# PE front stage of the edge loop: index spreading into PSUM and the hand-off of edge-attribute tiles to the transposes

A Trainium2 kernel in raw Bass, reviewed for correctness before it was run.

## The reference

~~~python
import numpy as np
import jax
import jax.numpy as jnp
def _softmax(x, axis=-1):
    return jax.nn.softmax(x, axis=axis)
def _gelu(x):
    return jax.nn.gelu(x, approximate=True)
def _silu(x):
    return jax.nn.silu(x)
def _sigmoid(x):
    return jax.nn.sigmoid(x)
def _layernorm(x, axis=-1, eps=1e-05):
    m = jnp.mean(x, axis=axis, keepdims=True)
    v = jnp.var(x, axis=axis, keepdims=True)
    return (x - m) / jnp.sqrt(v + eps)
def _scatter_add(tgt, idx, src, axis=0):
    return tgt.at[idx].add(src)
def _segment_sum(src, seg, n):
    return jax.ops.segment_sum(src, seg, n)
kernel_name = 'mk_gnn_resnorm_d1_gnn_r8_1a9384'
def setup_inputs(seed: int=0):
    np.random.seed(seed)
    _w = jnp.asarray
    def _rec_inputs():
        import jax
        import jax.numpy as jnp
        _gk = jax.random.key(seed)
        x = -0.0006008 + 1.001 * jax.random.normal(jax.random.fold_in(_gk, 1), (6250, 128), jnp.float32)
        _s = jax.random.randint(jax.random.fold_in(_gk, 2), (50000,), 0, 6250, jnp.int32)
        _d = jax.random.randint(jax.random.fold_in(_gk, 3), (50000,), 0, 6250, jnp.int32)
        _loop = jnp.arange(6250, dtype=jnp.int32)
        src = jnp.concatenate([_s, _d, _loop])
        dst = jnp.concatenate([_d, _s, _loop])
        _o = jnp.argsort(dst, stable=True)
        src = src[_o]
        dst = dst[_o]
        edge_attr_128 = 0.000167468 + 1.0002 * jax.random.normal(jax.random.fold_in(_gk, 11), (106250, 128), jnp.float32)
        return (x, src, dst, edge_attr_128)
    x, src, dst, edge_attr_128 = _rec_inputs()
    def _L0_gnn_setup():
        import jax, jax.numpy as jnp
        import numpy as np
        N_NODES = 2500
        N_EDGES = 40000
        D = 128
        LN_EPS = 1e-05
        key = jax.random.key(seed)
        k1, k2, k3, k4 = jax.random.split(key, 4)
        x = jax.random.normal(k1, (N_NODES, D), dtype=jnp.float32)
        edge_index = jax.random.randint(k2, (2, N_EDGES), 0, N_NODES, dtype=jnp.int64)
        edge_attr = jax.random.normal(k3, (N_EDGES, D), dtype=jnp.float32)
        W = jax.random.normal(k4, (3 * D, D), dtype=jnp.float32) / np.sqrt(3 * D)
        b = jnp.zeros((D,), dtype=jnp.float32)
        gamma = jnp.ones((D,), dtype=jnp.float32)
        beta = jnp.zeros((D,), dtype=jnp.float32)
        return {'x': x, 'edge_index': edge_index, 'edge_attr': edge_attr, 'W': W, 'b': b, 'gamma': gamma, 'beta': beta}
    _L0_gnn_all = _L0_gnn_setup()
    _L0_gnn_in = {k: v for k, v in _L0_gnn_all.items() if k in ('W', 'b', 'gamma', 'beta')}
    del _L0_gnn_all
    return {'x': x, 'src': src, 'dst': dst, 'edge_attr_128': edge_attr_128, 'L0_gnn_W': _L0_gnn_in['W'], 'L0_gnn_b': _L0_gnn_in['b'], 'L0_gnn_gamma': _L0_gnn_in['gamma'], 'L0_gnn_beta': _L0_gnn_in['beta']}
def reference(x, src, dst, edge_attr_128, L0_gnn_W, L0_gnn_b, L0_gnn_gamma, L0_gnn_beta):
    import jax
    import jax.numpy as jnp
    def _L0_gnn_ref(x, edge_index, edge_attr, W, b, gamma, beta):
        import jax, jax.numpy as jnp
        import numpy as np
        N_NODES = 2500
        N_EDGES = 40000
        D = 128
        LN_EPS = 1e-05
        row, col = (edge_index[0], edge_index[1])
        msg_in = jnp.concatenate([x[row], x[col], edge_attr], axis=-1)
        h = msg_in @ W + b
        mu = jnp.mean(h, axis=-1, keepdims=True)
        var = jnp.mean(jnp.square(h - mu), axis=-1, keepdims=True)
        h = (h - mu) * jax.lax.rsqrt(var + LN_EPS) * gamma + beta
        msg = jax.nn.relu(h)
        out = jax.ops.segment_sum(msg, row, num_segments=x.shape[0])
        return out
    edge_index = jnp.stack([src, dst])
    x = _layernorm(x + _L0_gnn_ref(x, edge_index, edge_attr_128, L0_gnn_W, L0_gnn_b, L0_gnn_gamma, L0_gnn_beta), axis=-1)
    return x
_drawn_inputs = setup_inputs
def setup_inputs(seed=0):
    import zlib
    import numpy as np
    out = dict(_drawn_inputs(seed))
    spreads = {'L0_gnn_b': (0.0, 0.1), 'L0_gnn_gamma': (1.0, 0.2), 'L0_gnn_beta': (0.0, 0.1)}
    factors = {}
    for name, (base, spread) in spreads.items():
        noise = np.random.default_rng([zlib.crc32(name.encode()), seed]).standard_normal(out[name].shape)
        drawn = base * np.exp(spread * noise) if base else spread * noise
        out[name] = jnp.asarray(drawn.astype(out[name].dtype))
    for name, factor in factors.items():
        out[name] = (out[name] * factor).astype(out[name].dtype)
    return out
~~~

## The kernel before

This version failed with a data race:

~~~text
RaceCondition: Single-core race (core 0)
READ(ea) without proper synchronization with prior op WRITE(ea) that updates ea_in0 to 16, but this READ only waited on ea_in0 >= 0. The prior op is SDMA packets on HWDGE queue of SP (qSPDynamicHW) engines 0,1,2,3,4,5,6,7,8,9,10,11,12,13,14,15 (#29 on engine 0).
Prior Instruction I-90 :  SP DMACopy wait:S[windows_ready]>=1 out=[dt.float32@ea_set:[[1024, 128], [1, 512]]] in=[dt.float32@in_edge_attr_set:[[512, 128], [1, 512]]] queue=qSPDynamicHW mode=Copy oob_is_err=True cce_op=AluOpType.bypass single_packet=False ant_dge_precooked=True  update:S[ea_in0]+=16
Current Instruction I-1860 :  PE Matmult wait:S[prep_ready]>=7 out=[dt.float32@pT_set:[[512, 128], [1, 128]]] in=[dt.float32@con_set:[[134, 128], [1, 128]], dt.float32@ea_set:[[1024, 128], [1, 128]]] start_tensor_calc=True stop_tensor_calc=True is_transpose=True tile_size=(128, 128) tile_position=(0, 0) 
~~~

~~~python
from contextlib import ExitStack
import concourse.bass as bass
from concourse import mybir
ALU = mybir.AluOpType
ACT = mybir.ActivationFunctionType
AX = mybir.AxisListType
F32 = mybir.dt.float32
BF16 = mybir.dt.bfloat16
I32 = mybir.dt.int32
P = 128
D = 128
TILES = 4
GROUP = TILES * P
EPS = 1e-5
ACCS = TILES
C_ID, C_POW, C_THR, C_IOTA, C_DUMP, C_END = 0, P, P + 2, P + 4, P + 5, P + 6
def shapes(nodes, edges):
    rows = -(-nodes // P)
    pairs = -(-edges // (2 * GROUP))
    return rows, pairs
def constants(nodes):
    import numpy as np
    c = np.zeros((P, C_END), np.float32)
    c[:, C_ID:C_ID + P] = np.eye(P)
    p = np.arange(P)
    low = p < P // 2
    c[:, C_POW] = np.where(low, 4.0 ** (p - 32.0), 0)
    c[:, C_POW + 1] = np.where(low, 0, 4.0 ** (p - 96.0))
    c[:, C_THR] = np.where(low, 2 * 4.0 ** (p - 32.0), 3e38)
    c[:, C_THR + 1] = np.where(low, 2.0 ** -100, 2 * 4.0 ** (p - 96.0))
    c[:, C_IOTA] = p
    c[:, C_DUMP] = shapes(nodes, P)[0] * P + p
    return c
def gnn_kernel(nc, x, src, dst, edge, W, b, gamma, beta, consts, out):
    N, E = x.shape[0], edge.shape[0]
    R, PAIRS = shapes(N, E)
    NPAD = P * R
    AROWS = NPAD + P
    WIN_MAX = NPAD - P
    FULLP, LASTR = N // R, N % R
    LASTE = E - (PAIRS - 1) * 2 * GROUP
    TAIL = LASTE - GROUP
    assert 0 < TAIL <= GROUP and PAIRS > 2 and PAIRS <= P
    RW = R * D
    HALF = FULLP // 16 * 16
    CH = 7
    assert R % CH == 0 and R // CH == 7
    CHUNKS = R // CH
    xa_rows = nc.dram_tensor("xa_rows", [NPAD, D], F32, kind="Internal").ap()
    xb_rows = nc.dram_tensor("xb_rows", [NPAD, D], F32, kind="Internal").ap()
    acc = [nc.dram_tensor(f"acc{k}", [AROWS, D], F32, kind="Internal").ap() for k in range(ACCS)]
    with ExitStack() as ctx:
        def sb(name, shape, dt=F32):
            return ctx.enter_context(nc.sbuf_tensor(name, shape, dt))
        def ps(name, shape, dt=F32):
            return ctx.enter_context(nc.psum_tensor(name, shape, dt))
        def sem(name):
            return ctx.enter_context(nc.semaphore(name))
        back = sb("back", [P, ACCS, RW])
        zeros = back[:, 0, 0:AROWS // P // 2 * D]
        x_now = back[:, 1, 0:2 * CH * D].rearrange("p (s j d) -> p s j d", s=2, d=D)
        tables = back[:, 2, 0:4 * CH * D].rearrange("p (s n j d) -> p s n j d", s=2, n=2, d=D)
        con = sb("con", [P, C_END])
        ident_h = sb("ident_h", [P, P], BF16)
        ones = sb("ones", [P, P])
        w = sb("w", [P, 3, D])
        wmean = sb("wmean", [P, 4])
        bias2 = sb("bias2", [P, 2, D])
        gamma_b = sb("gamma_b", [P, D])
        beta_b = sb("beta_b", [P, D])
        eps = sb("eps", [P, 1])
        ids_i = sb("ids_i", [P, 2, 2 * GROUP], I32)
        ids_f = sb("ids_f", [P, 2, 2 * GROUP])
        low_i = sb("low_i", [P, 2, 2 * GROUP], I32)
        low_h = sb("low_h", [P, 2, 2 * GROUP], BF16)
        high_h = sb("high_h", [P, 2, 2 * GROUP], BF16)
        src_f = sb("src_f", [P, PAIRS, 2, TILES])
        src_i = sb("src_i", [P, PAIRS, 2, TILES], I32)
        dst_i = sb("dst_i", [P, PAIRS, 2, TILES], I32)
        to_dump = sb("to_dump", [P, PAIRS, 2, TILES])
        span = sb("span", [P, 4, 2])
        diag = sb("diag", [P, 3, 2, P])
        win_f = sb("win_f", [P, PAIRS, 2])
        win_i = sb("win_i", [P, 2, 2, PAIRS], I32)
        xT = sb("xT", [P, 2, TILES, P])
        ea = sb("ea", [P, 2, TILES, D])
        eaT = sb("eaT", [P, 2, TILES, P])
        window = sb("window", [P, 2, D])
        same = sb("same", [P, 2, TILES, P])
        hot = sb("hot", [P, 2, TILES, P])
        gat = sb("gat", [P, 2, TILES, D])
        squared = sb("squared", [P, 2, TILES, D], BF16)
        squares = sb("squares", [P, 2, TILES])
        std = sb("std", [P, 2, TILES])
        rstd = sb("rstd", [P, 2, TILES])
        msg = sb("msg", [P, 2, TILES, D])
        summed = sb("summed", [P, 2, TILES, D])
        over = sb("over", [P, TILES, 2])
        dup = sb("dup", [P, TILES])
        shift = sb("shift", [P, TILES])
        src_now = [sb(f"src_now{s}", [P, TILES], I32) for s in range(2)]
        dst_now = [sb(f"dst_now{s}", [P, TILES], I32) for s in range(2)]
        row_now = [sb(f"row_now{s}", [P, TILES], I32) for s in range(2)]
        stats = sb("stats", [P, R, 6])
        moments = sb("moments", [P, R, 2])
        sdev = sb("sdev", [P, R])
        rdev = sb("rdev", [P, R])
        offset = sb("offset", [P, R])
        result = sb("result", [P, 2, CH, D])
        pT = ps("pT", [P, TILES, P])
        pS = ps("pS", [P, GROUP])
        pD = ps("pD", [P, GROUP])
        pH = [ps(f"pH{s}", [P, TILES, D]) for s in range(2)]
        pM = ps("pM", [P, TILES, D])
        pW = ps("pW", [P, TILES, 2])
        ident = con[:, C_ID:C_ID + P]
        con_in = sem("con_in")
        small_in = sem("small_in")
        x_in = [sem(f"x_in{s}") for s in range(2)]
        ids_in = sem("ids_in")
        pads_set = sem("pads_set")
        dve_step = sem("dve_step")
        prep_ready = sem("prep_ready")
        prep_pe = sem("prep_pe")
        windows_ready = sem("windows_ready")
        zeros_set = sem("zeros_set")
        x_turned = sem("x_turned")
        xT_copied = sem("xT_copied")
        node_done = [sem(f"node_done{i}") for i in range(4)]
        node_kept = [sem(f"node_kept{i}") for i in range(4)]
        tables_out = [sem(f"tables_out{s}") for s in range(2)]
        acc_set = sem("acc_set")
        ea_in = [sem(f"ea_in{s}") for s in range(2)]
        window_in = [sem(f"window_in{s}") for s in range(2)]
        gat_in = [sem(f"gat_in{s}") for s in range(2)]
        outside_in = sem("outside_in")
        settled = sem("settled")
        acc_added = [sem(f"acc_added{k}") for k in range(ACCS)]
        gather_go = sem("gather_go")
        scatter_go = sem("scatter_go")
        ids_ready = sem("ids_ready")
        ea_turned = sem("ea_turned")
        eaT_copied = sem("eaT_copied")
        src_spread = sem("src_spread")
        dst_spread = sem("dst_spread")
        same_built = sem("same_built")
        hot_built = sem("hot_built")
        weighed = sem("weighed")
        over_found = sem("over_found")
        dup_found = sem("dup_found")
        shift_found = sem("shift_found")
        rows_ready = sem("rows_ready")
        h_ready = sem("h_ready")
        squares_done = sem("squares_done")
        std_ready = sem("std_ready")
        rstd_ready = sem("rstd_ready")
        scaled = sem("scaled")
        z_ready = sem("z_ready")
        msg_ready = sem("msg_ready")
        combined = sem("combined")
        summed_ready = sem("summed_ready")
        back_in = [sem(f"back_in{c}") for c in range(CHUNKS)]
        half_sum = sem("half_sum")
        fin_var = sem("fin_var")
        fin_std = sem("fin_std")
        fin_scale = sem("fin_scale")
        fin_done = sem("fin_done")
        stored = [sem(f"stored{s}") for s in range(2)]
        def past(at, n):
            return not isinstance(at, int) or at >= n
        def run_pairs(eng, step):
            for s in range(2):
                step(0, s)
            with eng.Fori(1, PAIRS - 1) as q:
                for s in range(2):
                    step(q, s)
            for s in range(2):
                step(PAIRS - 1, s)
        def after(q, s):
            if s == 0:
                return q, 1
            if isinstance(q, int) and q == PAIRS - 1:
                return None
            return q + 1, 0
        def before(q, s):
            if s == 1:
                return q, 0
            if isinstance(q, int) and q == 0:
                return None
            return q - 1, 1
        def run_chunks(eng, step):
            step(0, 0)
            step(1, 1)
            with eng.Fori(1, CHUNKS // 2) as i:
                step(2 * i, 0)
                step(2 * i + 1, 1)
            step(CHUNKS - 1, 0)
        BATCHES = ((0, TILES), (TILES, CH))
        BANKS = ((0, 2), (2, 4), (4, 6), (6, 7))
        node_bank = (pS[:], pD[:], pM[:].rearrange("p k d -> p (k d)"), pT[:].rearrange("p k j -> p (k j)"))
        block = ctx.enter_context(nc.Block())
        @block.sync
        def _(sp):
            sp.dma_start(con[:], consts).then_inc(con_in, 16)
            sp.dma_start(w[:], W.rearrange("(c k) n -> k c n", k=P)).then_inc(small_in, 16)
            for row, to in ((b, bias2[:, 0, :]), (gamma, gamma_b[:]), (beta, beta_b[:])):
                sp.dma_start(to, row.rearrange("(a d) -> a d", a=1).to_broadcast([P, D])).then_inc(small_in, 16)
            x_full = x[0:FULLP * R, :].rearrange("(p j) d -> p j d", j=R)
            def load_x(c):
                slot, j0 = c % 2, c * CH
                if c >= 2:
                    sp.wait_ge(x_turned, 2 * (c - 1))
                last = min(LASTR - j0, CH)
                sp.dma_start(x_now[0:HALF, slot, :, :], x_full[0:HALF, j0:j0 + CH, :]
                             ).then_inc(x_in[slot], 16 if last > 0 else 32)
                sp.dma_start(x_now[HALF:FULLP, slot, :, :], x_full[HALF:FULLP, j0:j0 + CH, :]).then_inc(x_in[slot], 16)
                if last > 0:
                    sp.dma_start(x_now[FULLP:P, slot, 0:last, :],
                                 x[FULLP * R + j0:FULLP * R + j0 + last, :].rearrange("(p j) d -> p j d", p=P - FULLP)
                                 ).then_inc(x_in[slot], 16)
            load_x(0)
            load_x(1)
            sp.wait_ge(pads_set, 1)
            full = PAIRS - 1
            for n, ids in enumerate((src, dst)):
                for a, z in ((0, full // 16 * 16), (full // 16 * 16, full)):
                    sp.dma_start(ids_i[a:z, n, :], ids[a * 2 * GROUP:z * 2 * GROUP].rearrange("(p e) -> p e", e=2 * GROUP)
                                 ).then_inc(ids_in, 16)
                sp.dma_start(ids_i[full:full + 1, n, 0:LASTE],
                             ids[full * 2 * GROUP:E].rearrange("(p e) -> p e", p=1)).then_inc(ids_in, 16)
            for c in range(2, CHUNKS):
                load_x(c)
            sp.wait_ge(tables_out[0], 32 * (CHUNKS - CHUNKS // 2))
            sp.wait_ge(tables_out[1], 32 * (CHUNKS // 2))
            sp.wait_ge(windows_ready, 1)
            def step(q, s):
                g = 2 * q + s
                if past(g, 2):
                    sp.wait_ge(ea_turned, g - 1)
                if isinstance(q, int) and g == 2 * PAIRS - 1:
                    at, pt = g * GROUP, TAIL // TILES
                    sp.dma_start(ea[0:pt, s, :, :], edge[at:at + pt * TILES, :].rearrange("(p k) d -> p k d", k=TILES)
                                 ).then_inc(ea_in[s], 16)
                    if TAIL % TILES:
                        sp.dma_start(ea[pt:pt + 1, s, 0:TAIL % TILES, :],
                                     edge[at + pt * TILES:E, :].rearrange("(p k) d -> p k d", p=1)).then_inc(ea_in[s], 16)
                else:
                    sp.dma_start(ea[:, s, :, :], edge[bass.ds(g * GROUP, GROUP), :].rearrange("(p k) d -> p k d", k=TILES)
                                 ).then_inc(ea_in[s], 16)
                if past(g, 2):
                    sp.wait_ge(h_ready, g - 1)
                start = sp.value_load(win_i[0:1, 0, s, bass.ds(q, 1)], min_val=0, max_val=WIN_MAX)
                sp.dma_start(window[:, s, :], xb_rows[bass.ds(start, P), :]).then_inc(window_in[s], 16)
            run_pairs(sp, step)
            for k in range(ACCS):
                sp.wait_ge(acc_added[k], 16 * 2 * PAIRS)
            for c in range(CHUNKS):
                for k in range(ACCS):
                    sp.dma_start(back[:, k, c * CH * D:(c + 1) * CH * D],
                                 acc[k][0:NPAD, :].rearrange("(p j) d -> p j d", p=P)[:, c * CH:(c + 1) * CH, :]
                                 .rearrange("p j d -> p (j d)")).then_inc(back_in[c], 16)
            out_full = out[0:FULLP * R, :].rearrange("(p j) d -> p j d", j=R)
            for c in range(CHUNKS):
                slot, j0 = c % 2, c * CH
                last = min(LASTR - j0, CH)
                sp.wait_ge(fin_done, c + 1)
                sp.dma_start(out_full[0:HALF, j0:j0 + CH, :], result[0:HALF, slot, :, :]
                             ).then_inc(stored[slot], 16 if last > 0 else 32)
                sp.dma_start(out_full[HALF:FULLP, j0:j0 + CH, :], result[HALF:FULLP, slot, :, :]).then_inc(stored[slot], 16)
                if last > 0:
                    sp.dma_start(out[FULLP * R + j0:FULLP * R + j0 + last, :].rearrange("(p j) d -> p j d", p=P - FULLP),
                                 result[FULLP:P, slot, 0:last, :]).then_inc(stored[slot], 16)
            sp.wait_ge(stored[0], 48 * (CHUNKS - CHUNKS // 2))
            sp.wait_ge(stored[1], 48 * (CHUNKS // 2))
        @block.gpsimd
        def _(pool):
            pool.memset(ids_i[:, 0, :], NPAD - 1)
            pool.memset(ids_i[:, 1, :], N - 1).then_inc(pads_set, 1)
            def store_tables(c, slot):
                for i in range(4):
                    pool.wait_ge(node_kept[i], c + 1)
                for n, t in enumerate((xa_rows, xb_rows)):
                    pool.dma_start(t.rearrange("(p j) d -> p j d", p=P)[:, bass.ds(c * CH, CH), :], tables[:, slot, n, :, :]
                                   ).then_inc(tables_out[slot], 16)
            run_chunks(pool, store_tables)
            pool.wait_ge(tables_out[0], 32 * (CHUNKS - CHUNKS // 2))
            pool.wait_ge(tables_out[1], 32 * (CHUNKS // 2))
            outside_count = pool.alloc_register("outside_count")
            pool.reg_mov(outside_count, 0)
            def gather(q, s):
                g = 2 * q + s
                pool.wait_ge(ids_ready, g + 1)
                if past(g, 2):
                    pool.wait_ge(h_ready, g - 1)
                pool.sem_inc(gather_go, 1)
                for k in range(TILES):
                    pool.indirect_dma_start(gat[:, s, k, :], None, xa_rows,
                                            bass.IndirectOffsetOnAxis(ap=src_now[s][:, k:k + 1], axis=0)
                                            ).then_inc(gat_in[s], 16)
                outside = pool.value_load(win_i[0:1, 1, s, bass.ds(q, 1)], min_val=0, max_val=1)
                with pool.If(outside):
                    pool.wait_ge(gat_in[s], 16 * TILES * (q + 1))
                    pool.sem_inc(gather_go, 1)
                    for k in range(TILES):
                        pool.indirect_dma_start(gat[:, s, k, :], None, xb_rows,
                                                bass.IndirectOffsetOnAxis(ap=dst_now[s][:, k:k + 1], axis=0),
                                                compute_op=ALU.add).then_inc(outside_in, 16)
                    pool.reg_add(outside_count, outside_count, 16 * TILES)
                    pool.wait_ge(outside_in, pool.snap(outside_count))
                    pool.sem_inc(gather_go, 1)
                pool.sem_inc(settled, 1)
            def scatter(q, s):
                g = 2 * q + s
                pool.wait_ge(rows_ready, g + 1)
                pool.wait_ge(summed_ready, g + 1)
                for k in range(TILES):
                    if past(g, 1):
                        pool.wait_ge(acc_added[k], 16 * g)
                    pool.sem_inc(scatter_go, 1)
                    pool.indirect_dma_start(acc[k], bass.IndirectOffsetOnAxis(ap=row_now[s][:, k:k + 1], axis=0),
                                            summed[:, s, k, :], None, compute_op=ALU.add).then_inc(acc_added[k], 16)
            def step(q, s):
                nxt = after(q, s)
                if nxt:
                    gather(*nxt)
                if before(q, s):
                    scatter(*before(q, s))
            gather(0, 0)
            pool.wait_ge(acc_set, 16 * 2 * ACCS)
            run_pairs(pool, step)
            scatter(PAIRS - 1, 1)
            for c in range(CHUNKS):
                pool.wait_ge(back_in[c], 16 * ACCS)
                pool.tensor_tensor(back[:, 2, c * CH * D:(c + 1) * CH * D], back[:, 2, c * CH * D:(c + 1) * CH * D],
                                   back[:, 3, c * CH * D:(c + 1) * CH * D], ALU.add).then_inc(half_sum, 1)
        @block.vector
        def _(dve):
            count = [0]
            def link(ins):
                count[0] += 1
                ins.then_inc(dve_step, 1)
                dve.wait_ge(dve_step, count[0])
            dve.memset(zeros, 0.0).then_inc(zeros_set, 1)
            dve.memset(ones[:], 1.0)
            dve.memset(eps[:], EPS)
            link(dve.memset(bias2[:, 1, :], 0.0))
            dve.wait_ge(small_in, 64)
            for c in range(3):
                dve.tensor_reduce(wmean[:, c:c + 1], w[:, c, :], AX.X, ALU.add)
            link(dve.tensor_reduce(wmean[:, 3:4], bias2[:, 0, :], AX.X, ALU.add))
            link(dve.tensor_scalar(wmean[:], wmean[:], 1.0 / D, None, ALU.mult))
            for c in range(3):
                dve.tensor_scalar(w[:, c, :], w[:, c, :], wmean[:, c:c + 1], None, ALU.subtract)
            link(dve.tensor_scalar(bias2[:, 0, :], bias2[:, 0, :], wmean[:, 3:4], None, ALU.subtract))
            dve.wait_ge(con_in, 16)
            link(dve.tensor_copy(ident_h[:], ident))
            dve.nop().then_inc(prep_ready, 1)
            def keep(c, slot):
                if past(c, 2):
                    dve.wait_ge(tables_out[slot], 16 * (c - slot))
                for i, (a, z) in enumerate(BANKS):
                    dve.wait_ge(node_done[i], c + 1)
                    dve.tensor_tensor(tables[:, slot, :, a:z, :].rearrange("p n j d -> p j n d"),
                                      node_bank[i][:, 0:(z - a) * 2 * D]
                                      .rearrange("p (j n d) -> p j n d", n=2, d=D),
                                      bias2[:].unsqueeze(1).to_broadcast([P, z - a, 2, D]), ALU.add).then_inc(node_kept[i], 1)
            run_chunks(dve, keep)
            dve.wait_ge(ids_in, 16 * 6)
            dve.tensor_copy(ids_f[:], ids_i[:])
            link(dve.tensor_scalar(low_i[:], ids_i[:], P - 1, None, ALU.bitwise_and))
            dve.tensor_copy(low_h[:], low_i[:])
            link(dve.tensor_tensor(high_h[:], ids_i[:], low_i[:], ALU.subtract))
            df = ids_f[:, 1, :].rearrange("p (s e) -> p s e", s=2)
            dve.tensor_reduce(span[:, 0, :], df, AX.X, ALU.min)
            link(dve.tensor_reduce(span[:, 1, :], df, AX.X, ALU.max))
            link(dve.tensor_scalar(span[:, 2, :], span[:, 0, :], float(WIN_MAX), None, ALU.min))
            link(dve.tensor_tensor(span[:, 3, :], span[:, 1, :], span[:, 2, :], ALU.subtract))
            link(dve.tensor_scalar(span[:, 3, :], span[:, 3, :], float(P), None, ALU.is_ge))
            link(dve.scalar_tensor_tensor(span[:, 1, :], span[:, 3, :], -4.0 * NPAD, span[:, 2, :], ALU.mult, ALU.add))
            for n, at in enumerate((1, 2, 3)):
                for s in range(2):
                    ins = dve.tensor_scalar(diag[:, n, s, :], ident, span[:, at, s:s + 1], None, ALU.mult)
            link(ins)
            dve.nop().then_inc(prep_ready, 1)
            for n in range(2):
                for s in range(2):
                    dve.wait_ge(prep_pe, 2 * n + s + 1)
                    got = pH[s][:, :, 0:PAIRS].rearrange("p k q -> p q k")
                    if n == 0:
                        dve.tensor_copy(src_f[:, :, s, :], got)
                        link(dve.tensor_copy(src_i[:, :, s, :], got))
                    else:
                        link(dve.tensor_copy(dst_i[:, :, s, :], got))
                    dve.nop().then_inc(prep_ready, 1)
            link(dve.tensor_scalar(to_dump[:], src_f[:], -1.0, con[:, C_DUMP:C_DUMP + 1], ALU.mult, ALU.add))
            dve.wait_ge(prep_pe, 5)
            spread = pM[:, 0:2, 0:PAIRS].rearrange("p s q -> p q s")
            link(dve.tensor_scalar(win_f[:], spread, con[:, C_IOTA:C_IOTA + 1], None, ALU.add))
            link(dve.tensor_copy(win_i[:, 0, :, :], pM[:, 2:4, 0:PAIRS]))
            link(dve.tensor_copy(win_i[:, 1, :, :], pT[:, 0:2, 0:PAIRS]))
            dve.nop().then_inc(windows_ready, 1)
            dve.nop().then_inc(prep_ready, 1)
            def ids(q, s):
                g = 2 * q + s
                if past(q, 1):
                    dve.wait_ge(gat_in[s], 16 * TILES * q)
                if past(g, 2):
                    dve.wait_ge(settled, g - 1)
                dve.tensor_copy(src_now[s][:], src_i[:, bass.ds(q, 1), s, :].rearrange("p a k -> p (a k)"))
                dve.tensor_copy(dst_now[s][:], dst_i[:, bass.ds(q, 1), s, :].rearrange("p a k -> p (a k)")
                                ).then_inc(ids_ready, 1)
            def build(q, s):
                g = 2 * q + s
                dve.wait_ge(dst_spread, g + 1)
                if past(g, 2):
                    dve.wait_ge(h_ready, g - 1)
                dve.tensor_scalar(hot[:, s, :, :], pD[:].rearrange("p (j k) -> p k j", k=TILES),
                                  win_f[:, bass.ds(q, 1), s], None, ALU.is_equal).then_inc(hot_built, 1)
                dve.wait_ge(src_spread, g + 1)
                if past(g, 2):
                    dve.wait_ge(combined, g - 1)
                dve.tensor_tensor(same[:, s, :, :], pS[:].rearrange("p (j k) -> p k j", k=TILES),
                                  src_f[:, bass.ds(q, 1), s, :].rearrange("p a k -> p (a k)").unsqueeze(2)
                                  .to_broadcast([P, TILES, P]), ALU.is_equal).then_inc(same_built, 1)
            def scale(q, s):
                g = 2 * q + s
                dve.wait_ge(std_ready, g + 1)
                dve.reciprocal(rstd[:, s, :], std[:, s, :]).then_inc(rstd_ready, 1)
                dve.wait_ge(rstd_ready, g + 1)
                for k in range(TILES):
                    ins = dve.scalar_tensor_tensor(pH[s][:, k, :], pH[s][:, k, :], rstd[:, s, k:k + 1], gamma_b[:],
                                                   ALU.mult, ALU.mult)
                ins.then_inc(scaled, 1)
                dve.wait_ge(scaled, g + 1)
                dve.tensor_tensor(pH[s][:], pH[s][:], beta_b[:].unsqueeze(1).to_broadcast([P, TILES, D]), ALU.add
                                  ).then_inc(z_ready, 1)
            def rows(q, s):
                g = 2 * q + s
                dve.wait_ge(weighed, g + 1)
                dve.tensor_tensor(over[:], pW[:], con[:, C_THR:C_THR + 2].unsqueeze(1).to_broadcast([P, TILES, 2]),
                                  ALU.is_ge).then_inc(over_found, 1)
                dve.wait_ge(over_found, g + 1)
                dve.tensor_tensor(dup[:], over[:, :, 0], over[:, :, 1], ALU.max).then_inc(dup_found, 1)
                dve.wait_ge(dup_found, g + 1)
                dve.tensor_tensor(shift[:], dup[:], to_dump[:, bass.ds(q, 1), s, :].rearrange("p a k -> p (a k)"),
                                  ALU.mult).then_inc(shift_found, 1)
                dve.wait_ge(shift_found, g + 1)
                for k in range(ACCS):
                    if past(g, 2):
                        dve.wait_ge(acc_added[k], 16 * (g - 1))
                dve.tensor_tensor(row_now[s][:], shift[:], src_f[:, bass.ds(q, 1), s, :].rearrange("p a k -> p (a k)"),
                                  ALU.add).then_inc(rows_ready, 1)
            def step(q, s):
                nxt = after(q, s)
                nn = after(*nxt) if nxt else None
                if nxt:
                    build(*nxt)
                scale(q, s)
                if nn:
                    ids(*nn)
                rows(q, s)
            ids(0, 0)
            ids(0, 1)
            build(0, 0)
            run_pairs(dve, step)
            def moments_of(c):
                at = slice(c * CH * D, (c + 1) * CH * D)
                js = slice(c * CH, (c + 1) * CH)
                total = back[:, 0, at]
                dve.wait_ge(back_in[c], 16 * ACCS)
                link(dve.tensor_tensor(total, total, back[:, 1, at], ALU.add))
                dve.wait_ge(half_sum, c + 1)
                link(dve.tensor_tensor(total, total, back[:, 2, at], ALU.add))
                for j in range(c * CH, (c + 1) * CH):
                    ins = dve.bn_stats(stats[:, j, :], back[:, 0, j * D:(j + 1) * D])
                link(ins)
                for j in range(c * CH, (c + 1) * CH):
                    ins = dve.bn_aggr(moments[:, j, :], stats[:, j, :])
                ins.then_inc(fin_var, 1)
            def scale_of(c):
                js = slice(c * CH, (c + 1) * CH)
                dve.wait_ge(fin_std, c + 1)
                link(dve.reciprocal(rdev[:, js], sdev[:, js]))
                dve.scalar_tensor_tensor(offset[:, js], moments[:, js, 0], -1.0, rdev[:, js], ALU.mult, ALU.mult
                                         ).then_inc(fin_scale, 1)
            for c in range(CHUNKS):
                moments_of(c)
                scale_of(c)
        @block.scalar
        def _(act):
            act.dma_start(acc[0][0:N, :], x).then_inc(acc_set, 16)
            act.wait_ge(zeros_set, 1)
            act.dma_start(acc[0][N:AROWS, :].rearrange("(p j) d -> p (j d)", j=2),
                          zeros[0:(AROWS - N) // 2, 0:2 * D]).then_inc(acc_set, 16)
            for k in range(1, ACCS):
                halves = acc[k].rearrange("(h p j) d -> h p (j d)", h=2, p=P)
                for h in range(2):
                    act.dma_start(halves[h], zeros).then_inc(acc_set, 16)
            def xT_copy(c, slot):
                for i, (a, z) in enumerate(BATCHES):
                    act.wait_ge(x_turned, 2 * c + i + 1)
                    if past(c, 1):
                        for m in range(4):
                            act.wait_ge(node_done[m], c)
                    act.copy(xT[:, i, 0:z - a, :], pH[i][:, 0:z - a, :]).then_inc(xT_copied, 1)
            run_chunks(act, xT_copy)
            def eaT_copy(q, s):
                g = 2 * q + s
                act.wait_ge(ea_turned, g + 1)
                if past(g, 2):
                    act.wait_ge(h_ready, g - 1)
                act.copy(eaT[:, s, :, :], pT[:]).then_inc(eaT_copied, 1)
            def step(q, s):
                g = 2 * q + s
                nxt = after(q, s)
                act.wait_ge(h_ready, g + 1)
                for k in range(TILES):
                    ins = act.activation(squared[:, s, k, :], pH[s][:, k, :], ACT.Square, accum_out=squares[:, s, k:k + 1])
                ins.then_inc(squares_done, 1)
                act.wait_ge(squares_done, g + 1)
                act.activation(std[:, s, :], squares[:, s, :], ACT.Sqrt, bias=eps[:], scale=1.0 / D).then_inc(std_ready, 1)
                if before(q, s):
                    keep_sums(*before(q, s))
                if nxt:
                    eaT_copy(*nxt)
                act.wait_ge(z_ready, g + 1)
                if past(g, 2):
                    act.wait_ge(combined, g - 1)
                act.activation(msg[:, s, :, :], pH[s][:], ACT.Relu).then_inc(msg_ready, 1)
            def keep_sums(q, s):
                g = 2 * q + s
                act.wait_ge(combined, g + 1)
                for k in range(ACCS):
                    if past(g, 2):
                        act.wait_ge(acc_added[k], 16 * (g - 1))
                act.copy(summed[:, s, :, :], pM[:]).then_inc(summed_ready, 1)
            eaT_copy(0, 0)
            run_pairs(act, step)
            keep_sums(PAIRS - 1, 1)
            for c in range(CHUNKS):
                slot, js = c % 2, slice(c * CH, (c + 1) * CH)
                act.wait_ge(fin_var, c + 1)
                act.activation(sdev[:, js], moments[:, js, 1], ACT.Sqrt, bias=eps[:], scale=1.0).then_inc(fin_std, 1)
                act.wait_ge(fin_scale, c + 1)
                if c >= 2:
                    act.wait_ge(stored[slot], 48 * (c // 2))
                for j in range(c * CH, (c + 1) * CH):
                    ins = act.activation(result[:, slot, j - c * CH, :], back[:, 0, j * D:(j + 1) * D], ACT.Identity,
                                         bias=offset[:, j:j + 1], scale=rdev[:, j:j + 1])
                ins.then_inc(fin_done, 1)
        @block.tensor
        def _(pe):
            def turn_x(c, slot):
                pe.wait_ge(x_in[slot], 24 * (c - slot) + 48)
                for i, (a, z) in enumerate(BATCHES):
                    if past(c, 1):
                        pe.wait_ge(xT_copied, 2 * c - 1 + i)
                    for j in range(a, z):
                        ins = pe.transpose(pH[i][:, j - a, :], x_now[:, slot, j, :], ident)
                    ins.then_inc(x_turned, 1)
            def node_products(c, slot):
                for m, (a, z) in enumerate(BANKS):
                    pe.wait_ge(xT_copied, 2 * c + (1 if z <= TILES else 2))
                    if past(c, 1):
                        pe.wait_ge(node_kept[m], c)
                    bank = node_bank[m]
                    for j in range(a, z):
                        i = 0 if j < TILES else 1
                        ins = pe.matmul(bank[:, (j - a) * 2 * D:(j - a + 1) * 2 * D], xT[:, i, j - BATCHES[i][0], :],
                                        w[:, 0:2, :].rearrange("p n d -> p (n d)"), start=True, stop=True)
                    ins.then_inc(node_done[m], 1)
            def node_step(c, slot):
                turn_x(c, slot)
                node_products(c, slot)
            pe.wait_ge(prep_ready, 1)
            run_chunks(pe, node_step)
            pe.wait_ge(prep_ready, 2)
            pe.wait_ge(xT_copied, 2 * CHUNKS)
            for n in range(2):
                for s in range(2):
                    if n:
                        pe.wait_ge(prep_ready, 3 + s)
                    for k in range(TILES):
                        ids = ids_f[0:PAIRS, n, s * GROUP:(s + 1) * GROUP].rearrange("q (p k) -> q k p", k=TILES)
                        ins = pe.transpose(pH[s][:, k, 0:PAIRS], ids[:, k, :], ident[0:PAIRS, 0:PAIRS])
                    ins.then_inc(prep_pe, 1)
            for n in range(3):
                for s in range(2):
                    to = (pM[:, 2 * n + s, 0:PAIRS] if n < 2 else pT[:, s, 0:PAIRS])
                    ins = pe.matmul(to, ones[0:PAIRS, :], diag[0:PAIRS, n, s, 0:PAIRS], start=True, stop=True)
            ins.then_inc(prep_pe, 1)
            pe.wait_ge(prep_ready, 7)
            def front(q, s):
                g = 2 * q + s
                tail = isinstance(q, int) and g == 2 * PAIRS - 1 and TAIL % TILES
                for k in range(TILES):
                    ins = pe.transpose(pT[:, k, :], ea[:, s, k, :], ident)
                ins.then_inc(ea_turned, 1)
            def weigh(q, s):
                g = 2 * q + s
                pe.wait_ge(same_built, g + 1)
                if past(g, 1):
                    pe.wait_ge(over_found, g)
                for k in range(TILES):
                    ins = pe.matmul(pW[:, k, :], same[:, s, k, :], con[:, C_POW:C_POW + 2], start=True, stop=True)
                ins.then_inc(weighed, 1)
            def products(q, s):
                g = 2 * q + s
                pe.wait_ge(eaT_copied, g + 1)
                pe.wait_ge(hot_built, g + 1)
                pe.wait_ge(window_in[s], 16 * (q + 1))
                if past(g, 2):
                    pe.wait_ge(msg_ready, g - 1)
                pe.wait_ge(gat_in[s], 16 * TILES * (q + 1))
                pe.wait_ge(settled, g + 1)
                for k in range(TILES):
                    pe.matmul(pH[s][:, k, :], eaT[:, s, k, :], w[:, 2, :], start=True, stop=False)
                    pe.matmul(pH[s][:, k, :], hot[:, s, k, :], window[:, s, :], start=False, stop=False)
                    ins = pe.matmul(pH[s][:, k, :], ident, gat[:, s, k, :], start=False, stop=True)
                ins.then_inc(h_ready, 1)
            def combine(q, s):
                g = 2 * q + s
                pe.wait_ge(msg_ready, g + 1)
                if past(g, 1):
                    pe.wait_ge(summed_ready, g)
                for k in range(TILES):
                    ins = pe.matmul(pM[:, k, :], same[:, s, k, :], msg[:, s, k, :], start=True, stop=True)
                ins.then_inc(combined, 1)
            def step(q, s):
                nxt = after(q, s)
                products(q, s)
                if before(q, s):
                    combine(*before(q, s))
                if nxt:
                    front(*nxt)
                weigh(q, s)
            front(0, 0)
            run_pairs(pe, step)
            combine(PAIRS - 1, 1)
def kernel(x, src, dst, edge_attr_128, L0_gnn_W, L0_gnn_b, L0_gnn_gamma, L0_gnn_beta):
    import numpy as _np
    import concourse.bacc as _bacc
    from concourse import mybir as _mybir
    from concourse.bass_utils import run_bass_kernel_spmd as _run
    named = {"x": x, "src": src, "dst": dst, "edge_attr": edge_attr_128, "W": L0_gnn_W, "b": L0_gnn_b,
             "gamma": L0_gnn_gamma, "beta": L0_gnn_beta, "consts": constants(x.shape[0])}
    nc = _bacc.Bacc("TRN2", target_bir_lowering=False, num_devices=1)
    arrays, args = {}, []
    for name, a in named.items():
        a = _np.ascontiguousarray(a)
        arrays[f"in_{name}"] = a
        args.append(nc.dram_tensor(f"in_{name}", a.shape, _mybir.dt.from_np(a.dtype), kind="ExternalInput").ap())
    args.append(nc.dram_tensor("out_0", x.shape, _mybir.dt.float32, kind="ExternalOutput").ap())
    gnn_kernel(nc, *args)
    r = _run(nc, [arrays], core_ids=[0])
    return r.results[0]["out_0"]
~~~

## The change

The front stage prepares group g+1 on the tensor engine while group g is still being normalised. It broadcasts the group's dst and src ids over all partitions by multiplying a one-hot column of `ident_h` with the bf16 high and low parts of the ids, which accumulate in `pD` and `pS`. It then waits for the edge-attribute DMA and for ScalarE to have emptied `pT` before it transposes the four tiles. The vector engine builds the `hot` and `same` masks from the spread ids.

~~~diff
--- before.py
+++ after.py
@@ -592,8 +592,18 @@
             pe.wait_ge(prep_ready, 7)
             def front(q, s):
                 g = 2 * q + s
                 tail = isinstance(q, int) and g == 2 * PAIRS - 1 and TAIL % TILES
+                for n, to, used, ready in ((1, pD, hot_built, dst_spread), (0, pS, same_built, src_spread)):
+                    if past(g, 1):
+                        pe.wait_ge(used, g)
+                    pick = ident_h[0:PAIRS, bass.ds(q, 1)].to_broadcast([PAIRS, P])
+                    pe.matmul(to[:], pick, high_h[0:PAIRS, n, s * GROUP:(s + 1) * GROUP], start=True, stop=False)
+                    pe.matmul(to[:], pick, low_h[0:PAIRS, n, s * GROUP:(s + 1) * GROUP], start=False, stop=True
+                              ).then_inc(ready, 1)
+                pe.wait_ge(ea_in[s], 16 * (q + 2) if tail else 16 * (q + 1))
+                if past(g, 1):
+                    pe.wait_ge(eaT_copied, g)
                 for k in range(TILES):
                     ins = pe.transpose(pT[:, k, :], ea[:, s, k, :], ident)
                 ins.then_inc(ea_turned, 1)
             def weigh(q, s):
~~~

## The check

The check is the build for the chip, then a run in the instruction-level simulator with its race detector on. The run must end, and the outputs must be finite and agree with the reference within bounds. The ways it can end:

A. it passes
B. a data race: two accesses to the same memory (SBUF, PSUM or DRAM) that nothing orders, a PSUM bank conflict among them
C. a semaphore race: a wait that different increments can meet, or an increment or clear that is not ordered with a wait and can change what the wait sees
D. deadlock or hang: instructions wait on each other for ever, whether the build finds the cycle, the simulator stops, or the run times out
E. NaN or inf turns up in an output or on the way
F. wrong values: finite, but they differ from the reference by more than the check allows
G. a read of memory that was never written or still holds another tile's data, or an access out of bounds
H. the build refuses the kernel: no space, an operand or instruction that the hardware rules do not allow, or a check of the builder such as low-precision accumulation
I. the chip stops the program with an error

## The review, before the run

Sizes: N=6250 and E=106250 give R=49, PAIRS=104, NPAD=6272, LASTE=778, TAIL=266, so `TAIL % TILES` is 2. There are 208 groups.

**The reported race (`ea`).** SP writes `ea[:, s]` and PE reads it after `pe.wait_ge(ea_in[s], 16 * (q + 2) if tail else 16 * (q + 1))`.
- Each slot gains 16 per trip. In the last trip of slot 1, two DMAs (66 partitions, then one partition with 2 rows) bring it to 16·103+32 = 1680 = 16·(103+2).
- `front(103, 1)` is called from the unrolled `step(103, 0)`, so `q` is an int there and `tail` is true.
- SP refills a slot only after `ea_turned >= g-1`, when `front(g-2)` has consumed it. No two groups' increments overlap on one semaphore, so the partial DMA counts described on the Trainium skill's DMA page cannot mislead the wait.

**`pT`.** PE writes it and ACT reads it in `eaT_copy`. `pe.wait_ge(eaT_copied, g)` means copy g-1 is done. Earlier DVE reads of `pT` precede `prep_ready` 7. Safe.

**`pD`, `pS`.** DVE reads them in `build`. The next front waits `used >= g`, so build g-1 is finished, and the pairs (pD, hot_built, dst_spread) and (pS, same_built, src_spread) match `build`. Each bank holds one start/stop group at a time, so the bank-wide clear of written-bits in the skill's PSUM page harms nothing. `ready` is attached to the second matmul, and each semaphore rises by one per group, as `g + 1` expects.

**Cycle search.** PE runs products(g), combine(g-1), front(g+1), weigh(g). DVE runs build(g+1), scale(g), ids(g+2), rows(g).
- build(g+1) needs front(g+1), combined ≥ g and h_ready ≥ g. All come from PE work ahead of weigh(g).
- front(g+1) needs build(g) and eaT_copy(g), both from step g-1.
- combine(g-1) needs msg g-1, from ACT step g-1 after scale(g-1), and `summed_ready >= g-1`.
- Pool's gather(g+1) needs ids(g+1) from DVE step g-1. scatter(g-1) needs rows(g-1) and keep_sums(g-1).
- SP needs only ea_turned and h_ready at g-1.

Every edge points to earlier work. No cycle.

**Loop edges.** `after(102, 1)` gives a register 103 with s=0, which is not the tail. `bass.ds(q, 1)` reaches 103 of 128 columns. `past` returns true for registers, and in `front`, `build` and `products` g is at least 2 there.

**Other reuse.**
- `hot`, `eaT`, `window` and `gat` wait on h_ready g-1. `same` and `msg` wait on combined g-1.
- `pH` waits on msg_ready g-1, `pM` on summed_ready and `pW` on over_found.
- `row_now` and `summed` wait on acc_added 16(g-1).
- The DVE write of `shift` after the previous row addition read it rests on DVE's own waits on `over_found` and `dup_found` at g+1. Both increments are on DVE instructions issued after that addition.

**Operands.** `pick` is [104,128] bf16, `high_h` and `low_h` slices are [104,512] bf16, and the output is 512 fp32, exactly one bank. Out[m,n] = ids[q,n], as wanted.

**Numerics.** High parts are multiples of 128 up to 6144 and low parts are below 128. Both are exact in bf16, and the fp32 sum is exact, so `is_equal` holds. The powers-of-four duplicate test keeps only the last duplicate, and the others go to distinct dump rows, so no scatter repeats a row.

**Uninitialised reads.** In the tail group, unfilled `ea` rows keep finite data from group 205. Padding src is 6271, an accumulator row that never reaches the output.

**End phase.** `back` is refilled after `acc_added >= 3328` on all four accumulators. `stored` counts 48 per chunk, including the 32+16 form.

Least trusted place: `ident_h[0:PAIRS, bass.ds(q, 1)].to_broadcast([PAIRS, P])`, a zero-step stationary operand at a register offset. No other matmul here uses that form. The skill's tensor engine page puts a column step of 0 inside the fast-weight-load range, so nothing shown forbids it.

Chances: A 84%, B 4%, C 2%, D 3%, E 1%, F 2%, G 1%, H 2%, I 1%.
Forecast: A.

## The result

The version passed the check.

## Why

**The edge tiles in `ea`.** The earlier run decides this place. It reported a PE transpose that "only waited on ea_in0 >= 0". That instruction carries `wait:S[prep_ready]>=7`, and the first PE instruction after that wait in the earlier code is the first transpose of `front(0, 0)`.

The new line is `pe.wait_ge(ea_in[s], 16 * (q + 2) if tail else 16 * (q + 1))`. A slot gains 16 per trip, so group g in slot s completes at 16·(q+1). The last group, q=103 and s=1, uses two DMAs and completes at 16·103+32 = 1680 = 16·105.

A wait for 1664 there could be met by one DMA, or by a mixture of both, while rows are still arriving (not run). SP refills a slot only after `sp.wait_ge(ea_turned, g - 1)`, so counts of different groups do not mix.

**The spread ids in `pD` and `pS`.** In the earlier code nothing incremented `dst_spread` or `src_spread`, while `build(0, 0)` waits for `dst_spread` to reach 1. That version would have stuck there had the race not come first (not run). Now each semaphore rises by one per group, on the second matmul of the pair, and `build` waits for g+1.

Reuse is guarded by `pe.wait_ge(used, g)`.
- For `pD` the count is already covered: `products(g)` waits `hot_built` at g+1, and PE runs it before `front(g+1)`.
- For `pS` the guard matters most at `front(0, 1)`. Of the edge loop PE has then run `front(0, 0)` and `products(0, 0)`; the latter waits for `hot_built`, and DVE builds `same` after `hot`. Without the guard PE could write `pS` while DVE reads it (not run).
- From `front` of group 2 on, `combine` of the group two before it runs first. It waits for `msg_ready`, which follows `z_ready`, which DVE issues after the needed `same`.

A wait for g+1 instead of g would have closed a cycle: `front(g)` would need `build(g)`, which needs the spread from that same `front(g)` (not run).

**The transposes in `pT`.** `pe.wait_ge(eaT_copied, g)` states that ScalarE has copied group g-1. `products(g-1)`, earlier on PE, already waits for that count, so this line repeats an order that exists.

**Progress.** `front(g+1)` runs after `products(g)` and `combine(g-1)` and before `weigh(g)`. `build(g+1)` needs `h_ready` and `combined` at g, both produced ahead of that `front`. Every wait points to earlier work, and the run ended.

**Numbers.** With `start=True` on the high part and `start=False` on the low part, one 512-column bank holds one accumulation. The high parts are multiples of 128 up to 6144 and the low parts are below 128. Both are exact in bf16 and their fp32 sum is exact, so the spread ids reach `is_equal` exact.

**Not settled.** The pass shows that the added lines together were enough for this check. No run leaves out one of them, so which are needed singly rests on reading. The run shows the single shape N=6250, E=106250.

## On a chip

No chip run is shown. The PE takes `ident_h[0:PAIRS, bass.ds(q, 1)].to_broadcast([PAIRS, P])`, a zero-step operand at a register offset; the Trainium skill's tensor engine page puts a column step of 0 inside the range for fast weight load, but nothing shown reports a run of this form on silicon. Whether ScalarE's table-based `Sqrt` keeps the output within the bounds on a chip is also open, since the skill's ScalarE page gives it a loose accuracy budget.

## The review in hindsight

The review was right. The deciding steps were the count of `ea_in` through the split last load ("16·103+32 = 1680 = 16·(103+2)"), the pairing of each spread bank with its own semaphores, and the ordering of `front(g+1)` against `build` and `combine`.

One refinement is due. It credits `eaT_copied >= g` and the `used` waits with the protection of `pT`, `pD` and `pS` alike. `products(g)` already waits for `eaT_copied` and `hot_built` at g+1 before `front(g+1)`, so of these three reuse waits only the `same_built` one adds an order, and that plainly at `front(0, 1)`. This does not alter the forecast.

It also left unsaid that the earlier code had no increment of `dst_spread` or `src_spread`, so the spread matmuls were needed for progress as well as for values. The operand it trusted least passed the build and the simulator.

## What to carry to other kernels

When a stage is added to a pipelined loop, check each buffer in both directions: a wait that its data has arrived, and a wait that the last reader is done. Count the arrival semaphore through the last, split trip as well, because a DMA's data is known to have landed only at the full count. Check that every awaited semaphore has an increment somewhere. Then see which waits an earlier wait on the same engine already covers, and look hardest at the first trips, where the indirect orders do not yet exist.
